# Pacing the load of the adjacency count chunks against the progress of the scatter-add DMAs in the first aggregation pass

A Trainium2 kernel in raw Bass, reviewed for correctness before it was run.

## The reference

~~~python
import numpy as np
import jax
import jax.numpy as jnp
def _softmax(x, axis=-1):
    return jax.nn.softmax(x, axis=axis)
def _gelu(x):
    return jax.nn.gelu(x, approximate=True)
def _silu(x):
    return jax.nn.silu(x)
def _sigmoid(x):
    return jax.nn.sigmoid(x)
def _layernorm(x, axis=-1, eps=1e-05):
    m = jnp.mean(x, axis=axis, keepdims=True)
    v = jnp.var(x, axis=axis, keepdims=True)
    return (x - m) / jnp.sqrt(v + eps)
def _scatter_add(tgt, idx, src, axis=0):
    return tgt.at[idx].add(src)
def _segment_sum(src, seg, n):
    return jax.ops.segment_sum(src, seg, n)
kernel_name = 'mk_gnn_ffn_d2_gnn_r16_5e4a3f'
def setup_inputs(seed: int=0):
    np.random.seed(seed)
    _w = jnp.asarray
    def _rec_inputs():
        import jax
        import jax.numpy as jnp
        _gk = jax.random.key(seed)
        x = -0.0003713 + 1 * jax.random.normal(jax.random.fold_in(_gk, 1), (3125, 256), jnp.float32)
        _s = jax.random.randint(jax.random.fold_in(_gk, 2), (25000,), 0, 3125, jnp.int32)
        _d = jax.random.randint(jax.random.fold_in(_gk, 3), (25000,), 0, 3125, jnp.int32)
        _loop = jnp.arange(3125, dtype=jnp.int32)
        src = jnp.concatenate([_s, _d, _loop])
        dst = jnp.concatenate([_d, _s, _loop])
        _o = jnp.argsort(dst, stable=True)
        src = src[_o]
        dst = dst[_o]
        return (x, src, dst)
    x, src, dst = _rec_inputs()
    def _L0_gnn_setup():
        import jax, jax.numpy as jnp
        import numpy as np
        N = 3125
        E = 25000
        DIMS = [(256, 512), (512, 512), (512, 256)]
        EPS = 1e-05
        def _sage_bn_relu(h, src, dst, Wl, bl, Wr, gamma, beta):
            agg = jax.ops.segment_sum(h[src], dst, num_segments=N)
            deg = jax.ops.segment_sum(jnp.ones((src.shape[0],), h.dtype), dst, num_segments=N)
            mean_agg = agg / jnp.maximum(deg, 1.0)[:, None]
            out = mean_agg @ Wl + bl + h @ Wr
            mu = out.mean(axis=0)
            var = out.var(axis=0)
            out = (out - mu) * jax.lax.rsqrt(var + EPS) * gamma + beta
            return jax.nn.relu(out)
        key = jax.random.key(seed)
        ks = jax.random.split(key, 2 + 3 * len(DIMS))
        inp = {}
        inp['x'] = jax.random.normal(ks[0], (N, DIMS[0][0]), jnp.float32)
        inp['edge_index'] = jax.random.randint(ks[1], (2, E), 0, N, dtype=jnp.int64)
        for i, (di, do) in enumerate(DIMS):
            s = 1.0 / np.sqrt(di)
            k0, k1, k2 = jax.random.split(ks[2 + i], 3)
            inp[f'Wl{i}'] = jax.random.uniform(k0, (di, do), jnp.float32, -s, s)
            inp[f'bl{i}'] = jax.random.uniform(k1, (do,), jnp.float32, -s, s)
            inp[f'Wr{i}'] = jax.random.uniform(k2, (di, do), jnp.float32, -s, s)
            inp[f'gamma{i}'] = jnp.ones((do,), jnp.float32)
            inp[f'beta{i}'] = jnp.zeros((do,), jnp.float32)
        return inp
    _L0_gnn_all = _L0_gnn_setup()
    _L0_gnn_in = {k: v for k, v in _L0_gnn_all.items() if k in ('Wl0', 'bl0', 'Wr0', 'gamma0', 'beta0', 'Wl1', 'bl1', 'Wr1', 'gamma1', 'beta1', 'Wl2', 'bl2', 'Wr2', 'gamma2', 'beta2')}
    del _L0_gnn_all
    def _L0_ffn_setup():
        import jax, jax.numpy as jnp
        import numpy as np
        DIM = 256
        H = 8
        D = 64
        G = 64
        INNER = H * D
        SCALE = D ** (-0.5)
        key = jax.random.key(seed)
        ks = jax.random.split(key, 12)
        B, N = (4, 1024)
        x = jax.random.normal(ks[0], (B, N, DIM), dtype=jnp.float32)
        s = lambda fan_in: 1.0 / np.sqrt(fan_in)
        W_fx = jax.random.normal(ks[1], (DIM, INNER), dtype=jnp.float32) * s(DIM)
        b_fx = jnp.zeros((INNER,), dtype=jnp.float32)
        W_x = jax.random.normal(ks[2], (DIM, INNER), dtype=jnp.float32) * s(DIM)
        b_x = jnp.zeros((INNER,), dtype=jnp.float32)
        A = jax.random.normal(ks[3], (G, D), dtype=jnp.float32)
        Q, _ = jnp.linalg.qr(A.T)
        W_slice = Q[:, :G].astype(jnp.float32)
        b_slice = jnp.zeros((G,), dtype=jnp.float32)
        W_q = jax.random.normal(ks[4], (D, D), dtype=jnp.float32) * s(D)
        W_k = jax.random.normal(ks[5], (D, D), dtype=jnp.float32) * s(D)
        W_v = jax.random.normal(ks[6], (D, D), dtype=jnp.float32) * s(D)
        W_out = jax.random.normal(ks[7], (INNER, DIM), dtype=jnp.float32) * s(INNER)
        b_out = jnp.zeros((DIM,), dtype=jnp.float32)
        temperature = jnp.ones((1, H, 1, 1), dtype=jnp.float32) * 0.5
        return {'x': x, 'W_fx': W_fx, 'b_fx': b_fx, 'W_x': W_x, 'b_x': b_x, 'W_slice': W_slice, 'b_slice': b_slice, 'W_q': W_q, 'W_k': W_k, 'W_v': W_v, 'W_out': W_out, 'b_out': b_out, 'temperature': temperature}
    _L0_ffn_all = _L0_ffn_setup()
    _L0_ffn_in = {k: v for k, v in _L0_ffn_all.items() if k in ('W_fx', 'b_fx', 'W_x', 'b_x', 'W_slice', 'b_slice', 'W_q', 'W_k', 'W_v', 'W_out', 'b_out', 'temperature')}
    del _L0_ffn_all
    def _L1_gnn_setup():
        import jax, jax.numpy as jnp
        import numpy as np
        N_NODES = 6250
        F_DIM = 256
        NNZ = 100000
        def _prelu(x, a):
            return jnp.where(x >= 0, x, a * x)
        def _hconv(x, W, b, src, dst, n):
            xt = x @ W
            ones = jnp.ones(src.shape, xt.dtype)
            D = jax.ops.segment_sum(ones, src, num_segments=n)
            B = jax.ops.segment_sum(ones, dst, num_segments=n)
            Dinv = jnp.where(D > 0, 1.0 / D, 0.0)
            Binv = jnp.where(B > 0, 1.0 / B, 0.0)
            m = jax.ops.segment_sum(xt[src], dst, num_segments=n) * Binv[:, None]
            out = jax.ops.segment_sum(m[dst], src, num_segments=n) * Dinv[:, None]
            return out + b
        key = jax.random.key(seed)
        k0, k1, k2, k3 = jax.random.split(key, 4)
        x = jax.random.normal(k0, (N_NODES, F_DIM), dtype=jnp.float32)
        edge_index = jax.random.randint(k1, (2, NNZ), 0, N_NODES, dtype=jnp.int32)
        scale = (2.0 / F_DIM) ** 0.5
        W1 = jax.random.normal(k2, (F_DIM, F_DIM), dtype=jnp.float32) * scale
        W2 = jax.random.normal(k3, (F_DIM, F_DIM), dtype=jnp.float32) * scale
        b1 = jnp.zeros((F_DIM,), jnp.float32)
        b2 = jnp.zeros((F_DIM,), jnp.float32)
        a = jnp.full((1,), 0.25, jnp.float32)
        return {'x': x, 'edge_index': edge_index, 'W1': W1, 'b1': b1, 'W2': W2, 'b2': b2, 'a': a}
    _L1_gnn_all = _L1_gnn_setup()
    _L1_gnn_in = {k: v for k, v in _L1_gnn_all.items() if k in ('W1', 'b1', 'W2', 'b2', 'a')}
    del _L1_gnn_all
    def _L1_ffn_setup():
        import jax, jax.numpy as jnp
        import numpy as np
        TOP_K = 2
        LN_EPS = 1e-05
        key = jax.random.key(seed)
        ks = jax.random.split(key, 8)
        B, S, D, E, H = (16, 1024, 256, 8, 1024)
        x = jax.random.normal(ks[0], (B, S, D), dtype=jnp.float32)
        Wr = jax.random.normal(ks[1], (D, E), dtype=jnp.float32) * 0.1
        br = jnp.zeros((E,), dtype=jnp.float32)
        ln_g = jnp.ones((E, D), dtype=jnp.float32)
        ln_b = jnp.zeros((E, D), dtype=jnp.float32)
        W1 = jax.random.normal(ks[2], (E, D, H), dtype=jnp.float32) * (1.0 / np.sqrt(D))
        b1 = jnp.zeros((E, H), dtype=jnp.float32)
        W2 = jax.random.normal(ks[3], (E, H, D), dtype=jnp.float32) * (1.0 / np.sqrt(H))
        b2 = jnp.zeros((E, D), dtype=jnp.float32)
        return {'x': x, 'Wr': Wr, 'br': br, 'ln_g': ln_g, 'ln_b': ln_b, 'W1': W1, 'b1': b1, 'W2': W2, 'b2': b2}
    _L1_ffn_all = _L1_ffn_setup()
    _L1_ffn_in = {k: v for k, v in _L1_ffn_all.items() if k in ('Wr', 'br', 'ln_g', 'ln_b', 'W1', 'b1', 'W2', 'b2')}
    del _L1_ffn_all
    return {'x': x, 'src': src, 'dst': dst, 'L0_gnn_Wl0': _L0_gnn_in['Wl0'], 'L0_gnn_bl0': _L0_gnn_in['bl0'], 'L0_gnn_Wr0': _L0_gnn_in['Wr0'], 'L0_gnn_gamma0': _L0_gnn_in['gamma0'], 'L0_gnn_beta0': _L0_gnn_in['beta0'], 'L0_gnn_Wl1': _L0_gnn_in['Wl1'], 'L0_gnn_bl1': _L0_gnn_in['bl1'], 'L0_gnn_Wr1': _L0_gnn_in['Wr1'], 'L0_gnn_gamma1': _L0_gnn_in['gamma1'], 'L0_gnn_beta1': _L0_gnn_in['beta1'], 'L0_gnn_Wl2': _L0_gnn_in['Wl2'], 'L0_gnn_bl2': _L0_gnn_in['bl2'], 'L0_gnn_Wr2': _L0_gnn_in['Wr2'], 'L0_gnn_gamma2': _L0_gnn_in['gamma2'], 'L0_gnn_beta2': _L0_gnn_in['beta2'], 'L0_ffn_W_fx': _L0_ffn_in['W_fx'], 'L0_ffn_b_fx': _L0_ffn_in['b_fx'], 'L0_ffn_W_x': _L0_ffn_in['W_x'], 'L0_ffn_b_x': _L0_ffn_in['b_x'], 'L0_ffn_W_slice': _L0_ffn_in['W_slice'], 'L0_ffn_b_slice': _L0_ffn_in['b_slice'], 'L0_ffn_W_q': _L0_ffn_in['W_q'], 'L0_ffn_W_k': _L0_ffn_in['W_k'], 'L0_ffn_W_v': _L0_ffn_in['W_v'], 'L0_ffn_W_out': _L0_ffn_in['W_out'], 'L0_ffn_b_out': _L0_ffn_in['b_out'], 'L0_ffn_temperature': _L0_ffn_in['temperature'], 'L1_gnn_W1': _L1_gnn_in['W1'], 'L1_gnn_b1': _L1_gnn_in['b1'], 'L1_gnn_W2': _L1_gnn_in['W2'], 'L1_gnn_b2': _L1_gnn_in['b2'], 'L1_gnn_a': _L1_gnn_in['a'], 'L1_ffn_Wr': _L1_ffn_in['Wr'], 'L1_ffn_br': _L1_ffn_in['br'], 'L1_ffn_ln_g': _L1_ffn_in['ln_g'], 'L1_ffn_ln_b': _L1_ffn_in['ln_b'], 'L1_ffn_W1': _L1_ffn_in['W1'], 'L1_ffn_b1': _L1_ffn_in['b1'], 'L1_ffn_W2': _L1_ffn_in['W2'], 'L1_ffn_b2': _L1_ffn_in['b2']}
def reference(x, src, dst, L0_gnn_Wl0, L0_gnn_bl0, L0_gnn_Wr0, L0_gnn_gamma0, L0_gnn_beta0, L0_gnn_Wl1, L0_gnn_bl1, L0_gnn_Wr1, L0_gnn_gamma1, L0_gnn_beta1, L0_gnn_Wl2, L0_gnn_bl2, L0_gnn_Wr2, L0_gnn_gamma2, L0_gnn_beta2, L0_ffn_W_fx, L0_ffn_b_fx, L0_ffn_W_x, L0_ffn_b_x, L0_ffn_W_slice, L0_ffn_b_slice, L0_ffn_W_q, L0_ffn_W_k, L0_ffn_W_v, L0_ffn_W_out, L0_ffn_b_out, L0_ffn_temperature, L1_gnn_W1, L1_gnn_b1, L1_gnn_W2, L1_gnn_b2, L1_gnn_a, L1_ffn_Wr, L1_ffn_br, L1_ffn_ln_g, L1_ffn_ln_b, L1_ffn_W1, L1_ffn_b1, L1_ffn_W2, L1_ffn_b2):
    import jax
    import jax.numpy as jnp
    def _L0_gnn_ref(x, edge_index, Wl0, bl0, Wr0, gamma0, beta0, Wl1, bl1, Wr1, gamma1, beta1, Wl2, bl2, Wr2, gamma2, beta2):
        import jax, jax.numpy as jnp
        import numpy as np
        N = 3125
        E = 25000
        DIMS = [(256, 512), (512, 512), (512, 256)]
        EPS = 1e-05
        def _sage_bn_relu(h, src, dst, Wl, bl, Wr, gamma, beta):
            agg = jax.ops.segment_sum(h[src], dst, num_segments=N)
            deg = jax.ops.segment_sum(jnp.ones((src.shape[0],), h.dtype), dst, num_segments=N)
            mean_agg = agg / jnp.maximum(deg, 1.0)[:, None]
            out = mean_agg @ Wl + bl + h @ Wr
            mu = out.mean(axis=0)
            var = out.var(axis=0)
            out = (out - mu) * jax.lax.rsqrt(var + EPS) * gamma + beta
            return jax.nn.relu(out)
        src, dst = (edge_index[0], edge_index[1])
        params = [(Wl0, bl0, Wr0, gamma0, beta0), (Wl1, bl1, Wr1, gamma1, beta1), (Wl2, bl2, Wr2, gamma2, beta2)]
        h = x
        for Wl, bl, Wr, g, b in params:
            h = _sage_bn_relu(h, src, dst, Wl, bl, Wr, g, b)
        return h
    def _L0_ffn_ref(x, W_fx, b_fx, W_x, b_x, W_slice, b_slice, W_q, W_k, W_v, W_out, b_out, temperature):
        import jax, jax.numpy as jnp
        import numpy as np
        DIM = 256
        H = 8
        D = 64
        G = 64
        INNER = H * D
        SCALE = D ** (-0.5)
        B, N, _ = x.shape
        fx_mid = (x @ W_fx + b_fx).reshape(B, N, H, D).transpose(0, 2, 1, 3)
        x_mid = (x @ W_x + b_x).reshape(B, N, H, D).transpose(0, 2, 1, 3)
        temp = jnp.clip(temperature, 0.1, 5.0)
        slice_weights = jax.nn.softmax((x_mid @ W_slice + b_slice) / temp, axis=-1)
        slice_norm = slice_weights.sum(axis=2)
        slice_token = jnp.einsum('bhnc,bhng->bhgc', fx_mid, slice_weights)
        slice_token = slice_token / (slice_norm[..., None] + 1e-05)
        q = slice_token @ W_q
        k = slice_token @ W_k
        v = slice_token @ W_v
        attn = jax.nn.softmax(jnp.einsum('bhgc,bhkc->bhgk', q, k) * SCALE, axis=-1)
        out_slice = jnp.einsum('bhgk,bhkc->bhgc', attn, v)
        out_x = jnp.einsum('bhgc,bhng->bhnc', out_slice, slice_weights)
        out_x = out_x.transpose(0, 2, 1, 3).reshape(B, N, INNER)
        return out_x @ W_out + b_out
    def _L1_gnn_ref(x, edge_index, W1, b1, W2, b2, a):
        import jax, jax.numpy as jnp
        import numpy as np
        N_NODES = 6250
        F_DIM = 256
        NNZ = 100000
        def _prelu(x, a):
            return jnp.where(x >= 0, x, a * x)
        def _hconv(x, W, b, src, dst, n):
            xt = x @ W
            ones = jnp.ones(src.shape, xt.dtype)
            D = jax.ops.segment_sum(ones, src, num_segments=n)
            B = jax.ops.segment_sum(ones, dst, num_segments=n)
            Dinv = jnp.where(D > 0, 1.0 / D, 0.0)
            Binv = jnp.where(B > 0, 1.0 / B, 0.0)
            m = jax.ops.segment_sum(xt[src], dst, num_segments=n) * Binv[:, None]
            out = jax.ops.segment_sum(m[dst], src, num_segments=n) * Dinv[:, None]
            return out + b
        src, dst = (edge_index[0], edge_index[1])
        n = x.shape[0]
        h = _prelu(_hconv(x, W1, b1, src, dst, n), a)
        h = _hconv(h, W2, b2, src, dst, n) + x
        return _prelu(h, a)
    def _L1_ffn_ref(x, Wr, br, ln_g, ln_b, W1, b1, W2, b2):
        import jax, jax.numpy as jnp
        import numpy as np
        TOP_K = 2
        LN_EPS = 1e-05
        B, S, D = x.shape
        N = B * S
        xt = x.reshape(N, D)
        logits = xt @ Wr + br
        probs = jax.nn.softmax(logits, axis=-1)
        top_p, top_idx = jax.lax.top_k(probs, TOP_K)
        weights = top_p / top_p.sum(axis=-1, keepdims=True)
        mu = xt.mean(axis=-1, keepdims=True)
        var = ((xt - mu) ** 2).mean(axis=-1, keepdims=True)
        xn = (xt - mu) * jax.lax.rsqrt(var + LN_EPS)
        xe = xn[None, :, :] * ln_g[:, None, :] + ln_b[:, None, :]
        h = jax.nn.gelu(jnp.einsum('end,edh->enh', xe, W1) + b1[:, None, :], approximate=False)
        y = jnp.einsum('enh,ehd->end', h, W2) + b2[:, None, :]
        y_tok = jnp.transpose(y, (1, 0, 2))
        sel = jnp.take_along_axis(y_tok, top_idx[:, :, None], axis=1)
        out = (weights[:, :, None] * sel).sum(axis=1)
        return out.reshape(B, S, D)
    edge_index = jnp.stack([src, dst])
    x = x + _L0_gnn_ref(_layernorm(x, axis=-1), edge_index, L0_gnn_Wl0, L0_gnn_bl0, L0_gnn_Wr0, L0_gnn_gamma0, L0_gnn_beta0, L0_gnn_Wl1, L0_gnn_bl1, L0_gnn_Wr1, L0_gnn_gamma1, L0_gnn_beta1, L0_gnn_Wl2, L0_gnn_bl2, L0_gnn_Wr2, L0_gnn_gamma2, L0_gnn_beta2)
    x = x + _L0_ffn_ref(_layernorm(x, axis=-1)[None], L0_ffn_W_fx, L0_ffn_b_fx, L0_ffn_W_x, L0_ffn_b_x, L0_ffn_W_slice, L0_ffn_b_slice, L0_ffn_W_q, L0_ffn_W_k, L0_ffn_W_v, L0_ffn_W_out, L0_ffn_b_out, L0_ffn_temperature)[0]
    x = x + _L1_gnn_ref(_layernorm(x, axis=-1), edge_index, L1_gnn_W1, L1_gnn_b1, L1_gnn_W2, L1_gnn_b2, L1_gnn_a)
    x = x + _L1_ffn_ref(_layernorm(x, axis=-1)[None], L1_ffn_Wr, L1_ffn_br, L1_ffn_ln_g, L1_ffn_ln_b, L1_ffn_W1, L1_ffn_b1, L1_ffn_W2, L1_ffn_b2)[0]
    return x
_drawn_inputs = setup_inputs
def setup_inputs(seed=0):
    import zlib
    import numpy as np
    out = dict(_drawn_inputs(seed))
    spreads = {'L0_gnn_gamma0': (1.0, 0.2),
     'L0_gnn_beta0': (0.0, 0.1),
     'L0_gnn_gamma1': (1.0, 0.2),
     'L0_gnn_beta1': (0.0, 0.1),
     'L0_gnn_gamma2': (1.0, 0.2),
     'L0_gnn_beta2': (0.0, 0.1),
     'L0_ffn_b_fx': (0.0, 0.1),
     'L0_ffn_b_x': (0.0, 0.591),
     'L0_ffn_b_slice': (0.0, 0.8),
     'L0_ffn_b_out': (0.0, 0.1),
     'L0_ffn_temperature': (0.5, 0.6),
     'L1_gnn_b1': (0.0, 0.1),
     'L1_gnn_b2': (0.0, 0.1),
     'L1_ffn_br': (0.0, 0.1),
     'L1_ffn_ln_g': (1.0, 0.2),
     'L1_ffn_ln_b': (0.0, 0.297),
     'L1_ffn_b1': (0.0, 0.307),
     'L1_ffn_b2': (0.0, 0.1)}
    factors = {'L0_gnn_bl0': 8.0,
     'L0_gnn_bl1': 8.0,
     'L0_gnn_bl2': 8.0,
     'L0_ffn_W_x': 6.377,
     'L0_ffn_W_slice': 6.522,
     'L0_ffn_W_q': 8.0,
     'L0_ffn_W_k': 8.0}
    for name, (base, spread) in spreads.items():
        noise = np.random.default_rng([zlib.crc32(name.encode()), seed]).standard_normal(out[name].shape)
        drawn = base * np.exp(spread * noise) if base else spread * noise
        out[name] = jnp.asarray(drawn.astype(out[name].dtype))
    for name, factor in factors.items():
        out[name] = (out[name] * factor).astype(out[name].dtype)
    return out
~~~

## The kernel before

This version passed the check below.

Parts that the change does not touch are left out, as marked.

~~~python
import concourse.bass as bass
from concourse import mybir
from contextlib import ExitStack, contextmanager
P = 128
N = 3125
EDGES = 53125
F = 256
HID = 512
T = -(-N // P)
TAIL = N - (T - 1) * P
BT = 5
NB = T // BT
BC = BT * P
TURNS = 3
XT = -(-TURNS * BT * BC // (2 * 256))
HB = BC // 2
LAST = N - (NB - 1) * BC - HB
EC = -(-EDGES // P)
GQ = 8
GE = GQ * P
NG = EC // GQ
RW = 512
ER = EC * P // RW
RQ = RW // P
LOOK = 4
FIRST_GROUPS = 8
GROUP = GQ * 16
AROW = T * BC
SPREAD = 64
ZW = 2000
AHEAD = BT + 3
ASIZE = NB * P * AROW
EPS = 1e-5
LN_SCALE = 1024.0
BN_BOUND = 56.0
SCOL = 340
HEADS, DH, G = 8, 64, 64
EXPERTS, EH = 8, 1024
CAP = 256
CHUNKS = (2 * N + EXPERTS * (CAP - 1)) // CAP
SLOTS = CHUNKS * CAP
CT = CAP // P
SC = SLOTS // P
TR = 4 * P
EK = EH // P
EV = EK + 4
fp32, fp16, i32, u32 = mybir.dt.float32, mybir.dt.float16, mybir.dt.int32, mybir.dt.uint32
ALU, ACT, AX = mybir.AluOpType, mybir.ActivationFunctionType, mybir.AxisListType
class Order:
    def __init__(self, eng, sem):
        self.eng, self.sem, self.base, self.n, self.turn, self.per = eng, sem, 0, 0, None, 0
    def mark(self, ins):
        ins.then_inc(self.sem, 1)
        self.n += 1
    def settle(self):
        if self.turn is None:
            self.eng.wait_ge(self.sem, self.base + self.n)
        else:
            self.eng.wait_ge(self.sem, self.turn * self.per + (self.base + self.n))
    @contextmanager
    def loop(self, count, per):
        self.base, self.n = self.base + self.n, 0
        with self.eng.Fori(0, count) as i:
            self.turn, self.per = i, per
            yield i
            assert self.n == per, (self.n, per)
        self.base, self.n, self.turn = self.base + count * per, 0, None
    @contextmanager
    def loop_from(self, first, end, per):
        self.base, self.n = self.base + self.n - first * per, 0
        with self.eng.Fori(first, end) as i:
            self.turn, self.per = i, per
            yield i
            assert self.n == per, (self.n, per)
        self.base, self.n, self.turn = self.base + end * per, 0, None
def build(nc, x, src, dst, w, out):
    ctx = ExitStack()
    with ctx:
        def sb(name, shape, dt=fp32):
            return ctx.enter_context(nc.sbuf_tensor(name, shape, dt))
        def sem(name):
            return ctx.enter_context(nc.semaphore(name))
        def dram(name, shape, dt):
            return nc.dram_tensor(name, shape, dt, kind="Internal").ap()
        def runs(ap, **k):
            return ap.rearrange("p (a b) -> p a b", **k)
        at_flat = dram("at_counts", (ASIZE + GE * SPREAD, 1), fp16)
        odd_flat = dram("odd_counts", (ASIZE + GE * SPREAD, 1), fp16)
        ad_flat = dram("ad_counts", (ASIZE, 1), fp16)
        at = at_flat[0:ASIZE, :].rearrange("(b p r) a -> p b (r a)", b=NB, p=P)
        odd = odd_flat[0:ASIZE, :].rearrange("(b p r) a -> p b (r a)", b=NB, p=P)
        ad = ad_flat.rearrange("(b p r) a -> p b (r a)", b=NB, p=P)
        key_rows = dram("key_rows", (EC * P,), fp32)
        xn_rows = dram("xn_rows", (T * P, F), fp32)
        x_sum = dram("x_sum", (T * P + TR, F), fp32)
        evec_rows = dram("expert_vectors", (EXPERTS, P, EV), fp32)
        ring = sb("ring", [P, 8192])
        harena = sb("harena", [P, 12864])
        tarena = sb("tarena", [P, 4 * T * P + 2 * T])
        xrows = sb("xrows", [P, T, F])
        wl = sb("wl", [P, 2048])
        wr = sb("wr", [P, 2048])
        feat = sb("feat", [P, 4, BC])
        late = sb("late", [P, T * P])
        wxs = sb("wxs", [P, 2, HID])
        lane = sb("lane", [P, P])
        node_no = sb("node_no", [P, T])
        trash_row = sb("trash_row", [P, SC])
        ident = sb("ident", [P, P])
        ident16 = sb("ident16", [P, P], fp16)
        ones = sb("ones", [P, P])
        ones16 = sb("ones16", [P, P], fp16)
        tri = sb("tri", [P, P])
        ln_st = sb("ln_st", [P, T, 6])
        ln_mv = sb("ln_mv", [P, T, 2])
        ln_r = sb("ln_r", [P, T])
        ln_s = sb("ln_s", [P, T])
        rowmask = sb("rowmask", [P, T])
        bn_st = sb("bn_st", [P, 4, 2 * NB, 6])
        bn_mv = sb("bn_mv", [P, 4, 2])
        bn_k = sb("bn_k", [P, 4, 4])
        vec = [sb(f"vec{l}", [P, 3, 4]) for l in range(3)]
        amax = sb("amax", [P, T])
        sc = sb("sc", [P, 8])
        sc1 = sb("sc1", [1, 4])
        slice_bias = sb("slice_bias", [1, HID])
# ... lines 127 to 135 left out
        ps = ctx.enter_context(nc.psum_tensor("ps", [P, 8, 512], fp32))
# ... lines 137 to 148 left out
        row_block, first_block = harena[0:ER, 11313:11314], harena[0:1, 11314:11315]
        ekey = ring[:, 0:EC]
        espare = ring[:, EC:2 * EC]
        eweight = ring[:, 832:832 + 2 * GE - P]
        weight_ps = ps[:, 4:8, :].rearrange("p k c -> p (k c)")[:, 0:2 * GE - P]
        krow = ring[:, 2752:2752 + LOOK * GE].rearrange("p (a c) -> p a c", a=LOOK)
        ejunk = [late[:, q * GE // 2:(q + 1) * GE // 2].bitcast(fp16) for q in range(6)] + [
            ring[:, 6848 + q * GE // 2:6848 + (q + 1) * GE // 2].bitcast(fp16) for q in range(GQ - 6)]
        ecount = ring[:, 7872:7872 + 4 * GQ].rearrange("p (a c) -> p a c", a=4)
        eshift = ring[:, 7904:7904 + 4 * GQ].rearrange("p (a c) -> p a c", a=4)
        eidx = harena[:, 10600:10600 + EC].bitcast(i32)
        evalue = harena[:, 11016:11016 + EC // 2].bitcast(fp16)
        etrash_i = ring[:, 8000:8000 + GQ].bitcast(i32)
        etrash = ring[:, 8008:8008 + GQ]
        wx_in = tarena[:, 8192:8192 + 2 * HID].rearrange("p (a c) -> p a c", a=2)
        wxT = tarena[0:DH, 9216:9216 + HEADS * F].rearrange("p (h d) -> p h d", h=HEADS)
# ... lines 165 to 251 left out
            "consts_ready", "filled", "edges_in", "x_in", "zero_ready", "zeroed"))
        fold_in, fold_pe, fold_dve = map(sem, ("fold_in", "fold_pe", "fold_dve"))
        keys_dve, key_stored = map(sem, ("keys_dve", "key_stored"))
        krow_in = [sem(f"krow_in{s}") for s in range(LOOK)]
        compared, idx_ready, even_added, odd_added, tables_summed = map(sem, ("compared", "idx_ready", "even_groups_added", "odd_groups_added", "tables_summed"))
        odd_in, sum_out = ([sem(f"{name}{k}") for k in range(2)] for name in ("odd_counts_in", "sums_stored"))
        chunk_in = [sem(f"chunk_in{q}") for q in range(NB)]
        chunk_used = [sem(f"chunk_used{q}") for q in range(NB)]
        w0_in, wr1_in, wl1_in, w2_in = map(sem, ("first_weights_in", "wr1_in", "wl1_in", "w2_in"))
        dve_order, pool_order = sem("dve_order"), sem("pool_order")
        ln_var, ln_std, bn_done = map(sem, ("ln_var", "ln_std", "bn_done"))
        sc_col, sc_row, sc_pow, sc_all, sc_ready = map(sem, ("scale_columns", "scale_across", "scale_power", "scale_spread", "scale_ready"))
        ad_turned = [sem(f"ad_turned{s}") for s in range(TURNS)]
        ad_out = [sem(f"ad_stored{s}") for s in range(TURNS)]
        def fresh(tag, *names):
            return [sem(f"{tag}_{n}") for n in names]
        ent = [fresh(f"in{l}", "rows", "hi", "lo", "tps", "tcopied", "rps", "rdone") for l in range(3)] + [fresh("in3", "rows", "lo", "tps")]
        agg = [fresh(f"agg{l}", "mean", "ops", "odone") for l in range(3)]
        deg, degdone = fresh("agg0", "deg", "degdone")
        first_summed = sem("first_features_summed")
        late_w = sem("late_weights_in")
        f_rows, f_tps, f_tcp, f_lg, f_sub, f_exp, f_sw, f_used, f_swc = fresh(
            "ffn", "rows", "transposed", "copied", "logits", "shifted", "exps", "weights", "weights_used", "weightsT_copied")
        f_pe, f_dve, f_act, f_bias, f_sum, f_slot, f_rps, f_x = fresh("ffn", "pe", "dve", "act", "bias_added", "weights_summed", "slots_filled", "out_rows", "x")
        conv = fresh("conv_entry", "rows", "transposed", "copied", "products", "hi", "lo")
        c_bank, c_ones, c_square, c_norm, c_sum, c_deg, c_hi, c_read, c_h, c_x = fresh(
            "conv", "bank_summed", "ones", "squares", "norms", "squares_summed", "degrees", "hi", "sums_read", "hidden", "x")
        r_rows, r_tps, r_tcp, r_lg, r_lgc = fresh("route", "rows", "transposed", "copied", "logits", "logits_copied")
        r_dve, r_pe, r_act, r_const, r_hot = fresh("route", "dve", "pe", "act", "numbers", "one_hots")
        e_xn, xn_stored, r_rank = fresh("expert", "rows", "rows_stored", "ranks")
        row_in = [sem(f"chunk_rows_in{s}") for s in range(2)]
        e_in = [sem(f"chunk_vectors_in{s}") for s in range(2)]
        w1_in = [sem(f"expert_W1_in{s}") for s in range(2)]
        w2e_in = [sem(f"expert_W2_in{s}") for s in range(2)]
        e_tps, e_xe, e_hps, e_gelu, e_yps, e_b, e_y = fresh("expert", "transposed", "inputs", "hidden", "gelus", "outputs", "biased", "rows_out")
        moe_stored, y_added, y_used, out_stored = fresh("moe", "stored", "rows_added", "rows_used", "out_stored")
        block = ctx.enter_context(nc.Block())
        def nodes(b):
            return bass.ds(b * BC, BC)
        def scale_of(k):
            return sc[:, 4:7] if k == 2 else sc[:, 0:3]
        def two(ap):
            return ap.rearrange("p (h c) -> p h c", h=2)
        def three_stages(blocks, first, second, third, third_early=False):
            def turn(t, i):
                first(t, i)
                if third_early and (not isinstance(t, int) or t >= 2):
                    third(t - 2, (i - 2) % BT)
                if not isinstance(t, int) or t >= 1:
                    second(t - 1, (i - 1) % BT)
                if not third_early and (not isinstance(t, int) or t >= 2):
                    third(t - 2, (i - 2) % BT)
            for t in range(BT):
                turn(t, t)
            with blocks as b:
                for i in range(BT):
                    turn(b * BT + i, i)
            if third_early:
                third(T - 2, BT - 2)
            second(T - 1, BT - 1)
            if not third_early:
                third(T - 2, BT - 2)
            third(T - 1, BT - 1)
        def nothing(t, i):
            pass
        def before(i):
            return 2 if i >= 1 else 1
        DIMS = [(2, 4), (4, 4), (4, 2)]
        PASSES = [1, 2, 1]
        FIRST = [0, NB, 3 * NB, 4 * NB]
        @block.sync
        def _(sp):
            sp.wait_ge(filled, 2)
            cut = (ER - 1) * RW
            for a, e in ((0, src), (1, dst)):
                for p0, p1 in ((0, 96), (96, ER - 1)):
                    sp.dma_start(eint[p0:p1, a, :], e[p0 * RW:p1 * RW].rearrange("(p c) -> p c", c=RW)).then_inc(edges_in, 16)
                sp.dma_start(eint[ER - 1:ER, a, 0:EDGES - cut], e[cut:EDGES].rearrange("(p c) -> p c", p=1)).then_inc(edges_in, 16)
            sp.dma_start(wx_in, w["L0_ffn_W_x"].rearrange("(d p) f -> p d f", p=P)).then_inc(fold_in, 16)
            sp.dma_start(wsl, w["L0_ffn_W_slice"]).then_inc(fold_in, 16)
            sp.dma_start(bxT, w["L0_ffn_b_x"].rearrange("(h c) -> c h", c=DH), allow_slow_non_contiguous=True).then_inc(fold_in, 16)
            sp.dma_start(temp_row, w["L0_ffn_temperature"].rearrange("a h b c -> a (h b c)")).then_inc(fold_in, 16)
            sp.dma_start(bsl_row, w["L0_ffn_b_slice"].rearrange("(a g) -> a g", a=1)).then_inc(fold_in, 16)
            sp.wait_ge(keys_dve, 1)
            sp.dma_start(key_rows.rearrange("(p c) -> p c", c=RW), ekeyT).then_inc(key_stored, 16)
            sp.wait_ge(key_stored, 16)
            for s in range(LOOK):
                sp.dma_start(krow[:, s, :], key_rows[s * GE:(s + 1) * GE].partition_broadcast(P)).then_inc(krow_in[s], 16)
            sp.dma_start(xrows[:, 0:T - 1, :], x[0:(T - 1) * P, :].rearrange("(t p) d -> p t d", p=P)).then_inc(x_in, 16)
            sp.dma_start(xrows[0:TAIL, T - 1, :], x[(T - 1) * P:N, :]).then_inc(x_in, 16)
            with sp.Fori(0, NG // LOOK - 1) as i:
                for s in range(LOOK):
                    sp.wait_ge(compared, LOOK * i + (s + 1))
                    sp.dma_start(krow[:, s, :], key_rows[bass.ds(i * (LOOK * GE) + (s + LOOK) * GE, GE)].partition_broadcast(P)).then_inc(krow_in[s], 16)
            sp.wait_ge(idx_ready, NG)
            sp.wait_ge(keys_dve, 5)
            def load_chunks(table, b, done):
                for q in range(NB):
                    sp.wait_ge(chunk_used[q], done)
                    sp.dma_start(chunk_flat[q], table[:, bass.ds(b, 1), q * BT * BC:(q + 1) * BT * BC].rearrange("p o e -> p (o e)")).then_inc(chunk_in[q], 16)
            def released(k, b):
                landed = sp.value_load(release[:, k, b:b + 1], min_val=GROUP, max_val=NG * GROUP)
                sp.nop(nofuse=True)
                sp.wait_ge((even_added, odd_added)[k], landed)
                sp.nop(nofuse=True)
            def load_even(n):
                b, q = n // NB, n % NB
                sp.wait_ge(chunk_used[q], b + 1)
                if n >= NB:
                    sp.wait_ge(sum_out[(n - NB) % 2], 16 * ((n - NB) // 2 + 1))
                sp.dma_start(chunk_flat[q], at[:, b, q * BT * BC:(q + 1) * BT * BC]).then_inc(chunk_in[q], 16)
            def load_odd(n):
                b, q = n // NB, n % NB
                if n >= 2:
                    sp.wait_ge(tables_summed, n - 1)
                sp.dma_start(odd_chunk[n % 2], odd[:, b, q * BT * BC:(q + 1) * BT * BC]).then_inc(odd_in[n % 2], 16)
            for b in range(NB - 1):
                released(0, b)
                released(1, b)
                for q in range(NB):
                    load_even(b * NB + q)
                    load_odd(b * NB + q)
            released(0, NB - 1)
            for q in range(NB):
                load_even((NB - 1) * NB + q)
            released(1, NB - 1)
            for q in range(NB):
                load_odd((NB - 1) * NB + q)
            for k in range(2):
                sp.wait_ge(sum_out[k], 16 * len(range(k, NB * NB, 2)))
            for l in range(1, 3):
                with sp.Fori(0, NB) as b:
                    for k in range(PASSES[l]):
                        load_chunks(at, b, b * PASSES[l] + (FIRST[l] + k + 1))
            for s in range(TURNS):
                sp.wait_ge(ad_out[s], 16 * len(range(s, NB * NB, TURNS)))
            sp.dma_start(xrows[:, 0:XT, :], x[0:XT * P, :].rearrange("(t p) d -> p t d", p=P)).then_inc(x_in, 16)
            for c in range(4):
                with sp.Fori(0, NB) as b:
                    load_chunks(at if c % 2 == 0 else ad, b, b + (FIRST[3] + c * NB + 1))
            for q in range(NB):
                sp.wait_ge(chunk_used[q], FIRST[3] + 4 * NB + 1)
            sp.wait_ge(r_act, 2)
            for k0, k1, c0 in ((0, EK, 0), (EK, EK + 2, 64), (EK + 2, EV, 80)):
                sp.dma_start(evec_rows[:, :, k0:k1].rearrange("e p k -> p e k"),
                             evec[:, c0:c0 + EXPERTS * (k1 - k0)].rearrange("p (e k) -> p e k", e=EXPERTS), allow_slow_non_contiguous=True).then_inc(moe_stored, 16)
            sp.wait_ge(moe_stored, 16 * 3)
            sp.wait_ge(c_x, NB)
            sp.dma_start(x_sum[0:T * P, :].rearrange("(t p) d -> p t d", p=P), xrows[:, :, :]).then_inc(moe_stored, 16)
            sp.dma_start(x_sum[T * P:, :].rearrange("(t p) d -> p t d", p=P), xrows[:, 0:TR // P, :]).then_inc(moe_stored, 16)
            sp.wait_ge(r_dve, 2)
            def load_rows(c, s):
                e = bass.ds(sp.value_load(ids[:, bass.ds(c, 1)], min_val=0, max_val=EXPERTS - 1), 1)
                sp.dma_start(w1e[s], w["L1_ffn_W1"][e, :, :].rearrange("e (d p) h -> p (e d) h", p=P)).then_inc(w1_in[s], 16)
                sp.dma_start(evc[s], evec_rows[e, :, :].rearrange("e p k -> p (e k)")).then_inc(e_in[s], 16)
                return e
            def load_second(e, s):
                sp.dma_start(w2e[s], w["L1_ffn_W2"][e, :, :].rearrange("e (k p) o -> p (e k) o", p=P)).then_inc(w2e_in[s], 16)
                sp.dma_start(b2e[s], w["L1_ffn_b2"][e, :].rearrange("e o -> (e o)").partition_broadcast(P)).then_inc(w2e_in[s], 16)
            for s in range(2):
                load_second(load_rows(s, s), s)
            with sp.Fori(1, CHUNKS // 2) as g:
                for s in range(2):
                    sp.wait_ge(e_gelu, g * (2 * EK) + (s * EK - EK + 1))
                    sp.nop(nofuse=True)
                    e = load_rows(g * 2 + s, s)
                    sp.wait_ge(e_y, g * 2 + (s + 1))
                    sp.nop(nofuse=True)
                    load_second(e, s)
            sp.wait_ge(y_used, CHUNKS + 2)
            for b in range(NB):
                r = slice(b * BC, min((b + 1) * BC, N))
                sp.dma_start(out[r, :], x_sum[r, :]).then_inc(out_stored, 16)
            sp.wait_ge(out_stored, 16 * NB)
        @block.gpsimd
        def _(pool):
            o = Order(pool, pool_order)
            nc.gpsimd.memset(eint[:, 0:2, :], T * P - 1).then_inc(filled, 1)
            o.mark(nc.gpsimd.iota(row_group_i, pattern=[[0, 1]], base=RW, channel_multiplier=RW))
            nc.gpsimd.memset(xrows[:, T - 1, :], 0.0).then_inc(filled, 1)
            for q in range(NB):
                pool.sem_inc(chunk_used[q], 1)
            o.mark(nc.gpsimd.memset(ident[:, :], 0.0))
            o.mark(nc.gpsimd.memset(tri[:, :], 1.0))
            o.mark(nc.gpsimd.memset(rowmask[:, :], 1.0))
            o.mark(nc.gpsimd.memset(eweight, float(GE + 1)))
            o.mark(nc.gpsimd.memset(ones[:, :], 1.0))
            o.mark(nc.gpsimd.memset(ones16[:, :], 1.0))
            o.mark(nc.gpsimd.iota(const_i, pattern=[[1, P]], base=0, channel_multiplier=0))
            o.mark(nc.gpsimd.iota(node_i, pattern=[[P, T]], base=1, channel_multiplier=1))
            o.mark(nc.gpsimd.iota(trash_i.rearrange("p (a b) -> p a b", b=TR // P), pattern=[[0, SC * P // TR], [P, TR // P]], base=T * P + 1, channel_multiplier=1))
            o.mark(nc.gpsimd.iota(etrash_i, pattern=[[P * SPREAD, GQ]], base=ASIZE, channel_multiplier=SPREAD))
            o.settle()
            o.mark(nc.gpsimd.affine_select(out=ident[:, :], in_=ident[:, :], compare_op=ALU.not_equal, fill=1.0, base=0,
                                           pattern=[[-1, P]], channel_multiplier=1))
            o.mark(nc.gpsimd.affine_select(out=tri[:, :], in_=tri[:, :], compare_op=ALU.is_gt, fill=0.0, base=0,
                                           pattern=[[1, P]], channel_multiplier=-1))
            o.mark(nc.gpsimd.affine_select(out=rowmask[:, T - 1:T], in_=rowmask[:, T - 1:T], compare_op=ALU.is_gt, fill=0.0,
                                           base=TAIL, pattern=[[0, 1]], channel_multiplier=-1))
            o.mark(nc.gpsimd.tensor_copy(lane[:, :], const_i))
            o.mark(nc.gpsimd.tensor_copy(node_no[:, :], node_i))
            o.mark(nc.gpsimd.tensor_copy(trash_row[:, :], trash_i))
            o.mark(nc.gpsimd.affine_select(out=eweight, in_=eweight, compare_op=ALU.is_gt, fill=1.0, base=GE - P,
                                           pattern=[[-1, 2 * GE - P]], channel_multiplier=1))
            o.settle()
            nc.gpsimd.tensor_copy(ident16[:, :], ident[:, :]).then_inc(consts_ready, 1)
            def add_group(g, table, added):
                pool.wait_ge(idx_ready, g + 1)
                if g >= 2:
                    pool.wait_ge(added, g // 2 * GROUP)
                for c in range(g * GQ, (g + 1) * GQ):
                    nc.gpsimd.indirect_dma_start(
                        out=table, out_offset=bass.IndirectOffsetOnAxis(ap=eidx[:, c:c + 1], axis=0),
                        in_=evalue[:, c:c + 1], in_offset=None, compute_op=ALU.add).then_inc(added, 16)
            pool.wait_ge(idx_ready, 1)
            cleared = pool.value_load(release[:, 3, 0:1], min_val=64, max_val=64 + 32 * (NB - 1))
            pool.nop(nofuse=True)
            pool.wait_ge(zeroed, cleared)
            pool.nop(nofuse=True)
            for g in range(0, NG, 2):
                if g == FIRST_GROUPS:
                    pool.wait_ge(zeroed, 32 * (NB + 1))
                add_group(g, at_flat, even_added)
                add_group(g + 1, odd_flat, odd_added)
            pool.wait_ge(ent[0][5], NB * 4 + 1)
            pool.dma_start(wr2, w["L0_gnn_Wr1"].rearrange("(d p) f -> p d f", p=P)).then_inc(wr1_in, 16)
# ... lines 478 to 753 left out
        def _(dve):
            o = Order(dve, dve_order)
            V = nc.vector
# ... lines 757 to 770 left out
            for k in range(2, NB):
                step(V.scalar_tensor_tensor(out=eflt[:, 3, :], in0=eflt[:, 1, :], scalar=float(k * BC), in1=eflt[:, 3, :], op0=ALU.is_ge, op1=ALU.add))
            o.mark(V.tensor_reduce(row_block, eflt[:, 3, :], AX.X, ALU.max))
            step(V.tensor_scalar(ekeyT, eflt[:, 0, :], float(AROW), None, ALU.mult))
            step(V.scalar_tensor_tensor(out=ekeyT, in0=eflt[:, 2, :], scalar=float(BC - P * AROW), in1=ekeyT, op0=ALU.mult, op1=ALU.add))
# ... lines 776 to 779 left out
            dve.wait_ge(fold_pe, 1)
            step(V.tensor_reduce(first_block, ps[0:1, 1, 0:2 * FIRST_GROUPS], AX.X, ALU.max))
            step(V.tensor_scalar(release[:, 3, 0:1], first_block, 32.0, 64.0, ALU.mult, ALU.add))
            V.tensor_copy(ekey.rearrange("p (r a) -> p a r", a=RQ), ps[:, 0, 0:EC].rearrange("p (a r) -> p a r", a=RQ)).then_inc(keys_dve, 1)
            dve.wait_ge(keys_dve, 2)
            o.mark(V.tensor_tensor(espare.rearrange("p (g q) -> p g q", q=GQ), etrash.unsqueeze(1).to_broadcast([P, NG, GQ]),
                                   ekey.rearrange("p (g q) -> p g q", q=GQ), ALU.subtract))
            step(V.tensor_copy(weight_ps, eweight))
            def fold_weights():
                dve.wait_ge(fold_in, 16 * 5)
                step(V.tensor_scalar(temp_row, temp_row, 0.1, 5.0, ALU.max, ALU.min))
                V.reciprocal(rtemp[0:1, :], temp_row).then_inc(fold_dve, 1)
                dve.wait_ge(fold_pe, 2)
# ... lines 793 to 829 left out
            def half_scale(k, cols):
                V.tensor_reduce(scale_of(k)[:, 2:3], amax[:, 0:cols], AX.X, ALU.max).then_inc(sc_col, 1)
                scale_power(k)
                scale_back(k)
            def scale_power(k):
                dve.wait_ge(sc_row, k)
                step(V.tensor_reduce(sc1[:, 0:1], ps[0:1, 7, SCOL:SCOL + P], AX.X, ALU.max))
                step(V.tensor_scalar(sc1[:, 1:2], sc1[:, 0:1], 1e-30, None, ALU.max))
                V.tensor_scalar(sc1[:, 2:3].bitcast(i32), sc1[:, 1:2].bitcast(i32), 0x7F800000, None, ALU.bitwise_and).then_inc(sc_pow, 1)
            def scale_back(k):
# ... lines 840 to 843 left out
            def bn_bound(l):
                o.mark(V.scalar_tensor_tensor(out=amax[:, 0:4], in0=vec[l][:, 1, :], scalar=-1.0, in1=vec[l][:, 1, :], op0=ALU.mult, op1=ALU.max))
                o.mark(V.scalar_tensor_tensor(out=amax[:, 4:8], in0=vec[l][:, 2, :], scalar=-1.0, in1=vec[l][:, 2, :], op0=ALU.mult, op1=ALU.max))
                o.settle()
                step(V.scalar_tensor_tensor(out=amax[:, 0:4], in0=amax[:, 0:4], scalar=BN_BOUND, in1=amax[:, 4:8], op0=ALU.mult, op1=ALU.add))
            def block_releases():
# ... lines 850 to 857 left out
                dve.wait_ge(fold_pe, 5)
                V.tensor_reduce(last_group, ps[0:NB, 0, 0:ER], AX.X, ALU.max).then_inc(keys_dve, 1)
                dve.wait_ge(fold_pe, 6)
                groups, odd_groups = release[:, 2, :], release[:, 1, :]
                step(V.tensor_scalar(groups, ps[0:1, 0, P:P + NB], float(GE - RW), float(2 * GE), ALU.add, ALU.max))
                step(V.tensor_scalar(groups, groups, GE.bit_length() - 1, None, ALU.arith_shift_right))
                step(V.tensor_scalar(odd_groups, groups, 1, None, ALU.arith_shift_right))
# ... lines 865 to 867 left out
            def edges_of(i, ahead, groups=range(LOOK)):
                for s in groups:
                    dve.wait_ge(krow_in[s], i * 16 + (16 * ahead + 16))
                    g = i * (LOOK * GQ) + (ahead * LOOK + s) * GQ
                    for q in range(GQ):
                        ins = V.scalar_tensor_tensor(out=ejunk[q], in0=krow[:, s, :], scalar=ekey[:, bass.ds(g + q, 1)], in1=weight_ps[:, GE - P - q * P:2 * GE - P - q * P],
                                                     op0=ALU.is_equal, op1=ALU.mult, accum_out=ecount[:, s, q:q + 1])
                    ins.then_inc(compared, 1)
                    four = bass.ds(g, GQ)
                    dve.wait_ge(compared, i * LOOK + (ahead * LOOK + s + 1))
                    step(V.scalar_tensor_tensor(out=eshift[:, s, :], in0=ecount[:, s, :], scalar=float(GE + 1), in1=espare[:, four], op0=ALU.is_ge, op1=ALU.mult))
                    o.mark(V.tensor_scalar(evalue[:, four], ecount[:, s, :], float(GE), None, ALU.min))
                    V.tensor_tensor(eidx[:, four], eshift[:, s, :], ekey[:, four], ALU.add).then_inc(idx_ready, 1)
            edges_of(0, 0, range(0, 1))
# ... lines 882 to 908 left out
            for l in range(3):
# ... lines 910 to 926 left out
                def aggregated(b, width, between=nothing_between):
                    if l == 0:
                        dve.wait_ge(deg, b + 1)
                        d2 = two(deginv[:, nodes(b)])
                        step(V.tensor_scalar(d2, ps[:, 4:6, 0:HB], 1.0, None, ALU.max))
                        dve.nop(nofuse=True)
                        own = deginv[:, b * BC:min((b + 1) * BC, N)]
                        if b == NB - 1:
                            o.mark(V.memset(deginv[:, N:], 0.0))
# ... lines 936 to 1060 left out
            def f_shift(t, i):
                s = i % 3
                dve.wait_ge(f_lg, t + 2)
                step(V.tensor_tensor(logit[:, s, :], ps[:, i % 2, :], bias_rep, ALU.add))
                step(V.tensor_reduce(hmax[:, s, :], logit[:, s, :].rearrange(H8, h=HEADS), AX.X, ALU.max))
                V.tensor_tensor(logit[:, s, :].rearrange(H8, h=HEADS), logit[:, s, :].rearrange(H8, h=HEADS),
                                hmax[:, s, :].unsqueeze(2).to_broadcast([P, HEADS, G]), ALU.subtract).then_inc(f_sub, 1)
# ... lines 1068 to 1098 left out
            a4 = att.rearrange(H8, h=HEADS)
            step(V.tensor_reduce(hmax[0:DH, 0, :], lg4, AX.X, ALU.max))
            V.tensor_tensor(a4, lg4, hmax[0:DH, 0, :].unsqueeze(2).to_broadcast([DH, HEADS, G]), ALU.subtract).then_inc(f_dve, 1)
            dve.wait_ge(f_act, 1)
# ... lines 1103 to 1110 left out
            step(V.tensor_copy(amax[:, 0:1], wnorm[:, 0:1]))
            V.tensor_reduce(scale_of(3)[:, 2:3], amax[:, 0:1], AX.X, ALU.max).then_inc(sc_col, 1)
            dve.wait_ge(f_pe, 7)
            for k in range(2):
# ... lines 1115 to 1143 left out
            def edge_degree(b, c, i):
                if i < BT - 1:
                    dve.wait_ge(c_bank, b * (BT - 1) + (c * NB * (BT - 1) + i + 1))
                else:
                    dve.wait_ge(chunk_used[NB - 1], b + (FIRST[3] + c * NB + 2))
                step(V.tensor_scalar(rdeg[:, i:i + 1], ps[:, i, F:F + 1], 1.0, None, ALU.max))
            def edge_means(b, c):
                for i in range(BT):
# ... lines 1152 to 1182 left out
            for c in range(4):
# ... lines 1184 to 1191 left out
                with o.loop(NB, (BT, 3 * BT + 2, BT)[c]) as b:
# ... lines 1193 to 1203 left out
                    else:
                        edge_means(b, c)
                        step(V.tensor_scalar(negrows, zrows, 0.0, slope, ALU.min, ALU.mult))
                        V.scalar_tensor_tensor(out=rows2[:, blk, :], in0=zrows, scalar=0.0, in1=negrows, op0=ALU.max, op1=ALU.add).then_inc(c_h, 1)
                        dve.wait_ge(c_h, b + 1)
                        o.mark(V.tensor_reduce(amax[:, blk], rows2[:, blk, :], AX.X, ALU.max, apply_absolute_value=True))
            def block_norm(b, rows, k):
                blk = bass.ds(b * BT, BT)
# ... lines 1212 to 1227 left out
            def router_picks(t0, n):
# ... lines 1229 to 1231 left out
                for top, sel in ((top1[:, blk], sel1[:, blk, :]), (top2[:, blk], sel2[:, blk, :])):
                    step(V.tensor_reduce(top, here, AX.X, ALU.max))
                    step(V.tensor_tensor(pri_b, here, each(top), ALU.is_equal))
                    step(V.tensor_tensor(pri_b, pri_b, rank.unsqueeze(1).to_broadcast([P, BT, EXPERTS]), ALU.mult))
                    step(V.tensor_reduce(first_b, pri_b, AX.X, ALU.max))
                    step(V.tensor_tensor(sel, pri_b, each(first_b), ALU.is_equal))
                    step(V.scalar_tensor_tensor(out=here, in0=sel, scalar=-3e38, in1=here, op0=ALU.mult, op1=ALU.add))
                    step(V.tensor_tensor(sel, sel, each(rowmask[:, blk]), ALU.mult))
                V.tensor_tensor(picked[:, blk, :], sel1[:, blk, :], sel2[:, blk, :], ALU.add).then_inc(r_rank, 1)
            def output_block(b):
# ... lines 1242 to 1246 left out
                edge_means(b, 3)
                step(V.tensor_scalar(negrows, zrows, 0.0, slope, ALU.min, ALU.mult))
                step(V.scalar_tensor_tensor(out=zrows, in0=zrows, scalar=0.0, in1=negrows, op0=ALU.max, op1=ALU.add))
                V.tensor_tensor(xrows[:, blk, :], xrows[:, blk, :], zrows, ALU.add).then_inc(c_x, 1)
                dve.wait_ge(c_x, b + 1)
# ... lines 1252 to 1306 left out
            step(V.tensor_reduce(chunk_of, passed, AX.X, ALU.add))
            V.tensor_scalar(ids, chunk_of, float(EXPERTS - 1), None, ALU.min).then_inc(r_dve, 1)
            step(V.tensor_scalar(past, rowmask[:, T - 1:T], -float(SLOTS), float(SLOTS), ALU.mult, ALU.add))
            for k, sel in enumerate((sel1, sel2)):
# ... lines 1311 to 1331 left out
            step(V.tensor_copy(slot_node, ps[:, 3, 0:SC]))
            V.tensor_scalar(from_row, slot_node, -1.0, 0.0, ALU.add, ALU.max).then_inc(r_dve, 1)
            step(V.tensor_scalar(slot_pad, slot_node, 0.0, None, ALU.is_equal))
            step(V.tensor_tensor(slot_pad, slot_pad, trash_row[:, :], ALU.mult))
# ... lines 1336 to 1359 left out
        def _(pe):
            M = nc.tensor.matmul
# ... lines 1362 to 1625 left out
            def ffn_rows(t):
                pe.wait_ge(f_x, max(t, 1))
                for k in range(4):
                    ins = M(ps[:, 4 + t % 2, 0:F], tfeat[:, k, t * P:(t + 1) * P], pmat[:, k, :], start=(k == 0), stop=(k == 3))
                ins.then_inc(f_rps, 1)
            def turned(b, i, rows, tps, tcp, base=0):
                pe.wait_ge(rows, b * BT + (base + i + 1))
                pe.wait_ge(tcp, b * BT + (base + max(i - 1, 0) + 1))
                for f in range(2):
                    ins = nc.tensor.transpose(ps[:, i % 2, f * P:(f + 1) * P], urow[:, i, f * P:(f + 1) * P], ident[:, :])
# ... lines 1636 to 1758 left out
_INS = ["x", "src", "dst"]
def kernel(**inputs):
# ... lines 1761 to 1766 left out
    for name, value in inputs.items():
        a = _np.ascontiguousarray(value)
        arrays[name] = a
        aps[name] = nc.dram_tensor(name, a.shape, _mybir.dt.from_np(a.dtype), kind="ExternalInput").ap()
    out = nc.dram_tensor("out", (N, F), _mybir.dt.float32, kind="ExternalOutput").ap()
# ... lines 1772 to 1776 left out
~~~

## The change

The sync engine loads finished even and odd count chunks from DRAM while the gpsimd queue is still scatter-adding later edges into the two tables. The change spreads the loads of the first four blocks over the last quarter of the scatter stream, so that bulk chunk loads do not compete with the small indirect DMAs for the DMA engines. `paced(n)` turns a target count of stored edge columns, starting at `PACE_FROM` and growing by `PACE_STEP / 4` per chunk, into one threshold on `even_added` and one on `odd_added`. The existing `released` waits still guarantee that a block's counts have landed before it is read.

~~~diff
--- before.py
+++ after.py
@@ -17,8 +17,10 @@
 LAST = N - (NB - 1) * BC - HB
 EC = -(-EDGES // P)
 GQ = 8
 GE = GQ * P
+PACE_FROM = 3 * EC // 4
+PACE_STEP = 19
 NG = EC // GQ
 RW = 512
 ER = EC * P // RW
 RQ = RW // P
@@ -353,8 +355,13 @@
                 landed = sp.value_load(release[:, k, b:b + 1], min_val=GROUP, max_val=NG * GROUP)
                 sp.nop(nofuse=True)
                 sp.wait_ge((even_added, odd_added)[k], landed)
                 sp.nop(nofuse=True)
+            def paced(n):
+                stored = PACE_FROM + n * PACE_STEP // 4
+                pair, rest = divmod(stored, 2 * GQ)
+                sp.wait_ge(even_added, 16 * (pair * GQ + min(rest, GQ)))
+                sp.wait_ge(odd_added, 16 * (pair * GQ + max(rest - GQ, 0)))
             def load_even(n):
                 b, q = n // NB, n % NB
                 sp.wait_ge(chunk_used[q], b + 1)
                 if n >= NB:
@@ -368,8 +375,9 @@
             for b in range(NB - 1):
                 released(0, b)
                 released(1, b)
                 for q in range(NB):
+                    paced(b * NB + q)
                     load_even(b * NB + q)
                     load_odd(b * NB + q)
             released(0, NB - 1)
             for q in range(NB):
~~~

## The check

The check is the build for the chip, then a run in the instruction-level simulator with its race detector on. The run must end, and the outputs must be finite and agree with the reference within bounds. The ways it can end:

A. it passes
B. a data race: two accesses to the same memory (SBUF, PSUM or DRAM) that nothing orders, a PSUM bank conflict among them
C. a semaphore race: a wait that different increments can meet, or an increment or clear that is not ordered with a wait and can change what the wait sees
D. deadlock or hang: instructions wait on each other for ever, whether the build finds the cycle, the simulator stops, or the run times out
E. NaN or inf turns up in an output or on the way
F. wrong values: finite, but they differ from the reference by more than the check allows
G. a read of memory that was never written or still holds another tile's data, or an access out of bounds
H. the build refuses the kernel: no space, an operand or instruction that the hardware rules do not allow, or a check of the builder such as low-precision accumulation
I. the chip stops the program with an error

## The review, before the run

**Range and progress.** `EC` is 416, `NG` is 52 and `PACE_FROM` is 312. `paced` runs for n = 0..19, so `stored` goes from 312 to 312 + 361 // 4 = 402. At 402, `divmod(402, 16)` is (25, 2), giving waits of 3232 on `even_added` and 3200 on `odd_added`. Each semaphore ends at 26 groups × 8 × 16 = 3328, so every threshold is reachable.

**Deadlock.** SP has already passed `sp.wait_ge(idx_ready, NG)`. The gpsimd loop waits only on `idx_ready`, `zeroed` and its own `added` counts. None of these depends on a chunk load, so delaying SP closes no cycle.

**Data order.** `released(0, b)` and `released(1, b)` still precede the loads of each block. `load_even` keeps its `chunk_used` and `sum_out` waits, and `load_odd` keeps `tables_summed`. No buffer, index, shape or dtype changes. The added waits only delay SP, so values, NaN and bounds are as before.

**Interleave arithmetic.** Groups alternate even and odd, eight columns each. `min(rest, GQ)` and `max(rest - GQ, 0)` split a 16-column pair correctly as a count of issued DMAs.

**Meaning of the thresholds.** This is the place that deserves the least trust. `add_group` issues eight indirect DMAs back to back, each with `.then_inc(added, 16)`. It waits only before a group, through `pool.wait_ge(added, g // 2 * GROUP)`. At multiples of `GROUP` = 128, everything counted so far is complete, and which increments reached the value is fixed. The earlier waits shown on these semaphores stay on that grid: `released` carries a minimum of `GROUP` and a maximum of `NG * GROUP`, and its values come from group counts.

`paced` leaves the grid:
- n = 0: stored 312 gives pair 19, rest 8, so even 2560 = 20 × 128 and odd 2432 = 19 × 128. Both are clean.
- n = 1: stored 316 gives rest 12, so odd is 16 × (152 + 4) = 2496 = 19.5 × 128. This is met after half of the increments of eight DMAs in flight together.
- n = 2: stored 321 gives pair 20, rest 1, so even is 16 × 161 = 2576, again inside a group.

The Trainium skill's page "DMA: Bandwidth & Descriptors" says that DMAs are not ordered by sharing a queue. It also says that when DMAs in flight share one semaphore, increments of a later one can fill the count for an earlier one. So the value 2496 can be reached by different sets among the eight increments.

`released` does not make these waits redundant. For block 0 it covers about a fifth of the edges, roughly a dozen groups, while `paced` asks for about 39. The intermediate wait is really the one that releases SP.

As a throttle this is harmless for data, because no read relies on it. A detector of semaphore ambiguity judges the wait itself, however. The rest of the kernel avoids such waits with one semaphore per slot in flight: `krow_in[s]`, `chunk_in[q]`, `odd_in[n % 2]`, `sum_out[k]`. Rounding the thresholds to whole groups would remove the doubt.

**What could still let it pass.** The detector may treat increments from one gpsimd queue as ordered. The `zeroed` wait at 64 + 32·k is another mid-stream threshold, but whether its DMAs are serialised lies in lines not shown.

**Build.** The new waits use static integers. Several consecutive waits before a DMA already occur, as in the `ad_out` loop, so no builder refusal is expected.

Chances: A 34%, B 2%, C 59%, D 2%, E 0.5%, F 0.5%, G 0.5%, H 1%, I 0.5%.

Forecast: C

## The result

The version failed with a semaphore race.

~~~text
SemaphoreRace: SP (I-149) waits for semaphore $118 odd_groups_added >= 2496, which can be met by Pool (I-1874) (incremented it to 2448), Pool (I-1877) (incremented it to 2464), Pool (I-1880) (incremented it to 2480), Pool (I-1883) (incremented it to 2496) and also by Pool (I-1874) (incremented it to 2448), Pool (I-1877) (incremented it to 2464), Pool (I-1880) (incremented it to 2480), Pool (I-1883) (incremented it to 2496), Pool (I-1886) (incremented it to 2512), Pool (I-1889) (incremented it to 2528), Pool (I-1892) (incremented it to 2544), Pool (I-1895) (incremented it to 2560), Pool (I-1926) (incremented it to 2576), Pool (I-1929) (incremented it to 2592), Pool (I-1932) (incremented it to 2608), Pool (I-1935) (incremented it to 2624), Pool (I-1938) (incremented it to 2640), Pool (I-1941) (incremented it to 2656), Pool (I-1944) (incremented it to 2672), Pool (I-1947) (incremented it to 2688), Pool (I-1978) (incremented it to 2704), Pool (I-1981) (incremented it to 2720), Pool (I-1984) (incremented it to 2736), Pool (I-1987) (incremented it to 2752), Pool (I-1990) (incremented it to 2768), Pool (I-1993) (incremented it to 2784), Pool (I-1996) (incremented it to 2800), Pool (I-1999) (incremented it to 2816), Pool (I-2030) (incremented it to 2832), Pool (I-2033) (incremented it to [cut]
~~~

## The repair

A later version passed the same check. Against the failing version:

~~~diff
--- before.py
+++ after.py
@@ -12,27 +12,26 @@
 NB = T // BT
 BC = BT * P
 TURNS = 3
 XT = -(-TURNS * BT * BC // (2 * 256))
 HB = BC // 2
 LAST = N - (NB - 1) * BC - HB
 EC = -(-EDGES // P)
 GQ = 8
 GE = GQ * P
-PACE_FROM = 3 * EC // 4
-PACE_STEP = 19
 NG = EC // GQ
 RW = 512
 ER = EC * P // RW
 RQ = RW // P
 LOOK = 4
 FIRST_GROUPS = 8
 GROUP = GQ * 16
+PACE_FROM = 3 * NG // 4
 AROW = T * BC
 SPREAD = 64
 ZW = 2000
 AHEAD = BT + 3
 ASIZE = NB * P * AROW
 EPS = 1e-5
 LN_SCALE = 1024.0
 BN_BOUND = 56.0
 SCOL = 340
@@ -351,22 +350,20 @@
                 for q in range(NB):
                     sp.wait_ge(chunk_used[q], done)
                     sp.dma_start(chunk_flat[q], table[:, bass.ds(b, 1), q * BT * BC:(q + 1) * BT * BC].rearrange("p o e -> p (o e)")).then_inc(chunk_in[q], 16)
             def released(k, b):
                 landed = sp.value_load(release[:, k, b:b + 1], min_val=GROUP, max_val=NG * GROUP)
                 sp.nop(nofuse=True)
                 sp.wait_ge((even_added, odd_added)[k], landed)
                 sp.nop(nofuse=True)
             def paced(n):
-                stored = PACE_FROM + n * PACE_STEP // 4
-                pair, rest = divmod(stored, 2 * GQ)
-                sp.wait_ge(even_added, 16 * (pair * GQ + min(rest, GQ)))
-                sp.wait_ge(odd_added, 16 * (pair * GQ + max(rest - GQ, 0)))
+                stored = PACE_FROM + n * 3 // NB
+                sp.wait_ge((odd_added, even_added)[stored % 2], (stored + 1) // 2 * GROUP)
             def load_even(n):
                 b, q = n // NB, n % NB
                 sp.wait_ge(chunk_used[q], b + 1)
                 if n >= NB:
                     sp.wait_ge(sum_out[(n - NB) % 2], 16 * ((n - NB) // 2 + 1))
                 sp.dma_start(chunk_flat[q], at[:, b, q * BT * BC:(q + 1) * BT * BC]).then_inc(chunk_in[q], 16)
             def load_odd(n):
                 b, q = n // NB, n % NB
                 if n >= 2:
~~~

## Which parts matter

Each of these was run through the same check:

- only the part of the repair at lines 30 to 30 (from `AROW = T * BC`) of the failing version: passed the check
- only the part of the repair at lines 360 to 363 (from `stored = PACE_FROM + n * PACE_STEP // 4`) of the failing version: deadlocked ("DeadlockException: Deadlock detected! / simulate(): machine quiescent with 5 timeline(s) still parked — deadlock: /   core 0 I-143: parked on SemWait { wait: SyncWait { sync_type: semaphore, id: 118, ant_name: Some("odd_groups_added"), wait_mode: sem_ge_imm, wait_value: Some(19968), wait_reg: None }, receive_overhead_ns: 0 }")

## Why

**The fault.** The cause is the pair of thresholds in `paced`:

`sp.wait_ge(even_added, 16 * (pair * GQ + min(rest, GQ)))`
`sp.wait_ge(odd_added, 16 * (pair * GQ + max(rest - GQ, 0)))`

They count single columns, that is, single indirect DMAs. `add_group` issues eight DMAs on one semaphore with nothing between them. On that semaphore it waits only before a group, through `pool.wait_ge(added, g // 2 * GROUP)`. Only at multiples of `GROUP` = 128 is it settled which DMAs have made up the count.

For n = 0, `stored` is 312. The waits are 2560 = 20 × 128 on `even_added` and 2432 = 19 × 128 on `odd_added`. Neither is in the printed part of the report.

For n = 1, `stored` is 316, `pair` 19 and `rest` 12. The even wait is 2560 again. The odd wait is 16 × (152 + 4) = 2496, four DMAs into the odd group that runs from 2448 to 2560. That is the reported wait, `odd_groups_added >= 2496`. The tool names one set of four increments, and a longer set with the other four of that group and some of later groups.

**An off-grid value alone is not enough.** The run with only `PACE_FROM = 3 * NG // 4` added shows this. That later assignment overrides 312 with 39, and the old formula stays. At n = 0, `stored` is 39 and the even wait is 368, which is no multiple of 128, yet the run passed.

The likely reason is that `released` had already waited for more. In block 0 the largest paced values are 512 even and 416 odd. About a fifth of 53125 edges, some eleven groups, must have landed by then, roughly 768 and 640. At n = 19, `stored` is only 129, against some 340 columns already released. This rests on expected edge counts, since part of the `release` arithmetic is left out. If so, that part passes by making the pacing empty.

**The repair.** It needs both of its working parts.
- The new body of `paced` waits for `(stored + 1) // 2 * GROUP` on one semaphore, always a whole number of groups. The next group of that table is not issued before the count is reached, so exactly the earlier DMAs meet it.
- `PACE_FROM = 3 * NG // 4` = 39 puts the start in groups. `stored` then runs from 39 to 50, and the largest wait is 25 × 128 = 3200, below the final 3328.

The new body alone deadlocked. With `PACE_FROM` still 312, n = 0 asks for 313 // 2 × 128 = 19968 on `odd_added`, the value in the message. The semaphore never exceeds 3328.

Together they cure the fault and keep the pacing: 39 to 50 groups is nearly the old 312 to 402 columns. Deleting `PACE_FROM = 3 * EC // 4` and `PACE_STEP` is tidying.

**Not settled.** The message is cut, and it does not say why increments of later groups stand in the second set. All the increments named are Pool's, so issue from one engine's queue did not clear this wait; how the detector orders such increments in general is not shown.

## On a chip

Probably only the checker objects: `paced` guards no data, and the loads still stand behind `released`, `chunk_used`, `sum_out` and `tables_summed`, so a different mix of finished DMAs would only shift when SP proceeds. This rests on the code and on the skill's DMA page, which says that increments of DMAs sharing a semaphore in flight can fill each other's counts; no chip run is shown.

## The review in hindsight

The review was right, and two steps decided it. First it computed the n = 1 threshold, "odd is 16 × (152 + 4) = 2496 = 19.5 × 128", which is the value in the tool's message, and set it against the one place where `add_group` waits.

The second step was to ask whether an earlier wait already covered it: "The intermediate wait is really the one that releases SP." The run with only the new `PACE_FROM` supports asking this, because off-grid thresholds passed there.

"A detector of semaphore ambiguity judges the wait itself" held here: the wait was reported although no read relies on it. That same run has the wait 368 and passed, which suggests that the waits already behind SP count as well. The 34% for a pass hung mainly on whether increments from one gpsimd queue might count as ordered; the report shows that this did not clear the wait.

## What to carry to other kernels

Check every computed threshold over all trips, and check whether an earlier wait on the same engine already covers it. When the unit of a threshold changes, change its constants with it: column counts put into a formula for groups asked for 19968 on a semaphore that ends at 3328. A part of a repair that passes may only have made the wait empty.
